# A change to a kernel

A Trainium2 kernel in raw Bass. Each change is traced through the code before it is run; then its result is given, and at the end why.

## The inputs

From the reference program:

~~~python
kernel_name = 'mk_macaron_d4_jaxref_r8_2a4abe'
~~~

The reference program's inputs, by name, type and shape:

~~~text
L0_attn_w: float32 [16, 256, 128]
L0_attn_Wq: float32 [128, 128]
L0_attn_Wk: float32 [128, 128]
L0_attn_Wv: float32 [128, 128]
L0_attn_Wr: float32 [128, 128]
L0_attn_u_bias: float32 [16, 8]
L0_attn_v_bias: float32 [16, 8]
L0_ffn_bn_gamma: float32 [128]
L0_ffn_bn_beta: float32 [128]
L0_ffn_w_q: float32 [2048, 128]
L0_ffn_keys_p: float32 [8, 32, 2, 128]
L0_ffn_down: float32 [8192, 128]
L0_ffn_up: float32 [8192, 128]
L1_attn_W_qkv: float32 [384, 128]
L1_attn_W_o: float32 [128, 128]
L1_ffn_wqkv: float32 [2, 128, 1536]
L1_ffn_q_scale: float32 [2, 64]
L1_ffn_k_scale: float32 [2, 64]
L1_ffn_wo: float32 [2, 512, 128]
L1_ffn_ln_g: float32 [2, 128]
L1_ffn_ln_b: float32 [2, 128]
L1_ffn_w1: float32 [2, 128, 682]
L1_ffn_b1: float32 [2, 682]
L1_ffn_w2: float32 [2, 341, 128]
L1_ffn_b2: float32 [2, 128]
L2_attn_W_q: float32 [128, 128]
L2_attn_W_k: float32 [128, 128]
L2_attn_W_v: float32 [128, 128]
L2_attn_b_q: float32 [128]
L2_attn_b_k: float32 [128]
L2_attn_b_v: float32 [128]
L2_ffn_router_w: float32 [128, 64]
L2_ffn_gate_w: float32 [64, 128, 64]
L2_ffn_up_w: float32 [64, 128, 64]
L2_ffn_down_w: float32 [64, 64, 128]
L2_ffn_shared_gate_w: float32 [128, 64]
L2_ffn_shared_up_w: float32 [128, 64]
L2_ffn_shared_down_w: float32 [64, 128]
L3_attn_latent_queries: float32 [1, 64, 16, 8]
L3_attn_W_k: float32 [128, 128]
L3_attn_W_v: float32 [128, 128]
L3_attn_W_g: float32 [1024, 128]
L3_attn_W_p: float32 [128, 128]
L3_ffn_w_gate: int32 [384, 128]
L3_ffn_w_up: int32 [384, 128]
L3_ffn_w_down: int32 [128, 384]
~~~

## The kernel

This version passes the check below. Parts that the changes do not touch are left out, as marked.

~~~python
from contextlib import ExitStack
import numpy as np
import concourse.bass as bass
from concourse import mybir
F32 = mybir.dt.float32
I32 = mybir.dt.int32
U32 = mybir.dt.uint32
ALU = mybir.AluOpType
ACT = mybir.ActivationFunctionType
AX = mybir.AxisListType.X
ds = bass.ds
P = 128
D = 128
NB = 16
L = 256
# ... lines 16 to 18 left out
BLK = 512
# ... lines 20 to 40 left out
def constants():
# ... lines 42 to 67 left out
    half = np.arange(0, 64, 2, dtype=f)
    inv = (1.0 / 10000.0 ** (half / f(64))).astype(f).astype(np.float64)
    base = ((half + 0.4 * 64) / (1.4 * 64)).astype(np.float64)
# ... lines 71 to 158 left out
def layer_norm(nc, tag, X, XN, ones_mean, eps, learned=None):
    with Phase(nc, tag) as ph:
# ... lines 161 to 163 left out
        at = [slice(s * BLK, (s + 1) * BLK) for s in range(NBLK)]
# ... lines 165 to 170 left out
        with nc.Block() as block:
# ... lines 172 to 212 left out
            def _(act):
# ... lines 214 to 216 left out
                for half in range(2):
                    part = range(half * NBLK // 2, (half + 1) * NBLK // 2)
# ... lines 219 to 229 left out
def full_attention(nc, tag, R, XN, A, W, ident):
    scale = D ** -0.5
    with Phase(nc, tag) as ph:
        xs = ph.sb("xs", [P, L])
        qT, kT = ph.sb("qT", [P, L]), ph.sb("kT", [P, L])
        V = ph.sb("V", [P, 2, D])
        S, E = ph.sb("S", [P, 2, L]), ph.sb("E", [P, 2, L])
        ET = ph.sb("ET", [P, 2, 2, P])
# ... lines 238 to 243 left out
        OT = ph.ps("OT", [P, 2, 512])
        names = ("loaded cleared staged projected v_made v_copied qk_ready scored shifted exped summed shared turned "
                 "turned_copied valued trip_done passed").split()
        sm = {n: ph.sem(n) for n in names}
        with nc.Block() as block:
# ... lines 249 to 258 left out
            def _(pe):
                pe.wait_ge(sm["loaded"], 64)
                with pe.Fori(0, NB) as b:
# ... lines 262 to 277 left out
                    for t in range(2):
                        pe.wait_ge(sm["turned_copied"], 2 * b + t + 1)
                        for c in range(2):
                            o = pe.matmul(OT[:, t, 0:P], V[:, c, :], ET[:, t, c, :], start=c == 0, stop=c == 1)
                        o.then_inc(sm["valued"], 1)
            @block.scalar
            def _(act):
                act.wait_ge(sm["loaded"], 64)
                with act.Fori(0, NB) as b:
# ... lines 287 to 291 left out
                    act.activation(V[:, :, :], VP[:, 0:L].rearrange("p (t c) -> p t c", t=2), ACT.Copy).then_inc(sm["v_copied"], 1)
# ... lines 293 to 296 left out
                    for t in range(2):
                        act.wait_ge(sm["turned"], 2 * b + t + 1)
                        act.activation(ET[:, t, :, :], TU[:, t, 0:L].rearrange("p (c q) -> p c q", c=2),
                                       ACT.Copy).then_inc(sm["turned_copied"], 1)
            @block.vector
            def _(dve):
# ... lines 303 to 305 left out
                with dve.Fori(0, NB) as b:
# ... lines 307 to 319 left out
                    dve.wait_ge(sm["valued"], 2 * b + 2)
                    at = R[:, seq].rearrange("p (t q) -> p t q", t=2)
                    dve.scalar_tensor_tensor(at, OT[:, :, 0:P], bias[:, 2:3], at, ALU.add, ALU.add).then_inc(sm["trip_done"], 1)
PART_OF_Q = (0, 0, 1, 0, 2, 1, 1, 2)
PART_OF_K = (0, 1, 0, 2, 0, 1, 2, 1)
def strip_attention(nc, tag, kind, R, XN, A, W, ident, shifted=None):
    rel = kind == "rel"
    NH, HD, G, WIN = 16, 8, 8, 384
    NW = 3 if rel else 2
    BF = mybir.dt.bfloat16
    scale = HD ** -0.5
    BEGIN, TAIL, PAIRS = G - 1, G - 1, NB * G
    NT = 1 if rel else 2
    blocks = [(0, 0), (1, 0), (0, 1), (1, 1)] if rel else [(0, 0), (1, 0), (1, 1)]
    keys = (lambda t: L) if rel else (lambda t: P * (t + 1))
    with Phase(nc, tag) as ph:
        xs = ph.sb("xs", [P, L])
        wq, wk, wv = (ph.sb(n, [P, P]) for n in ("wq", "wk", "wv"))
        spread = ph.sb("spread", [P, 2, 3, G, 2, 8, 8], BF)
        whole, rest1, rest2 = (ph.sb(n, [P, NW, L]) for n in ("whole", "rest1", "rest2"))
        part = ph.sb("part", [P, 2, 3, NW, L], BF)
        strips = ph.sb("strips", [P, G, NW, L + 2], BF)
        S, E = ph.sb("S", [P, 2, 2, 2, L]), ph.sb("E", [P, 2, 2, 2, L])
        least = ph.sb("least", [P, 2, 2, 2])
        ET = ph.sb("ET", [P, 2, 4, len(blocks), P])
        V = ph.sb("V", [P, 2, 2, NH, 32])
# ... lines 346 to 349 left out
        OT = ph.ps("OT", [P, 2, L])
        PJ, EX = ph.ps("PJ", [P, 512]), ph.ps("EX", [P, 512])
        if rel:
# ... lines 353 to 355 left out
            RP = ph.sb("RP", [P, G, 2 * L], BF)
# ... lines 357 to 364 left out
        names = ("loaded cleared prepared staged projected prepped crossed parts_made split spread_qk spread_v strips_qk "
                 "strips_v x_made x_kept scored shifted exped turned et_copied valued ot_kept backed recips normed o_turned o_copied "
                 "final added v_made v_copied rp_made rp_kept rp_split rp_spread rp_ready passed").split()
        sm = {n: ph.sem(n) for n in names}
        written = [[ph.sem(f"written{i}{t}") for t in range(2)] for i in range(2)] if rel else None
        landed = [[ph.sem(f"landed{i}{t}") for t in range(2)] for i in range(4)] if rel else None
        loads = 16 * (7 if rel else 8)
        def until(eng, sem, value):
            if not isinstance(value, int) or value > 0:
                eng.wait_ge(sem, value)
# ... lines 375 to 386 left out
        with nc.Block() as block:
            @block.sync
            def _(sp):
# ... lines 390 to 392 left out
                if not rel:
# ... lines 394 to 428 left out
            def _(pool):
                pool.memset(spread[:, :, :, :, :, :, :].rearrange("p w k g r c d -> p (w k g r c d)"), 0.0).then_inc(sm["prepared"], 1)
                pool.memset(strips[:, :, :, :], 0.0).then_inc(sm["cleared"], 1)
                pool.memset(V[:, :, :, :, :], 0.0).then_inc(sm["cleared"], 1)
                pool.wait_ge(sm["cleared"], 2)
                pool.memset(V[:, :, :, :, HD:HD + 1], 1.0).then_inc(sm["cleared"], 1)
                pool.wait_ge(sm["prepared"], 1)
                for w, parts_of in enumerate((PART_OF_Q, PART_OF_K)):
                    for c in range(8):
                        o = pool.tensor_copy(spread[:, w, parts_of[c], :, :, c, :],
                                             ident[:, :].rearrange("p (g r d) -> p g r d", g=G, r=2))
# ... lines 440 to 455 left out
                def split(n, par):
                    if not rel:
# ... lines 458 to 460 left out
                    if not isinstance(n, int) or n > 1:
                        pool.wait_ge(sm["spread_qk"], G * (n - 1))
                        if rel:
                            pool.wait_ge(sm["spread_v"], G * (n - 1))
# ... lines 465 to 467 left out
                if rel:
                    pool.wait_ge(sm["rp_kept"], 1)
                    pool.sem_inc(sm["passed"], 1)
                    two = (lambda x: x[:, 0:2, :].rearrange("p w n -> p (w n)"))
                    in_parts(sm["rp_split"], two(whole), (two(rest1), two(rest2)), [rpart[:, k, :] for k in range(3)], 0)
                    pool.wait_ge(sm["rp_split"], 5)
                stage(0)
                split(0, 0)
                stage(1)
                split(1, 1)
                with pool.Fori(0, NB // 2 - 1) as i:
                    for s in range(2):
                        stage(2 * i + s + 2)
                        split(2 * i + s + 2, s)
            @block.tensor
            def _(pe):
                pe.wait_ge(sm["loaded"], loads)
                pe.wait_ge(sm["prepared"], 2)
                pe.wait_ge(sm["cleared"], 3)
                if rel:
                    pe.matmul(EX[:, :], wr[:, :], emb[:, :], start=True, stop=True).then_inc(sm["rp_made"], 1)
                    pe.wait_ge(sm["rp_split"], 5)
                    for g in range(G):
                        if g >= 2:
                            pe.wait_ge(sm["rp_ready"], g - 1)
                        for n in range(3):
                            o = pe.matmul(XP[:, g % 2, :], spread[:, 1, n, g, :, :, :], rpart[:, n, :], start=n == 0, stop=n == 2)
                        o.then_inc(sm["rp_spread"], 1)
                    pe.wait_ge(sm["rp_ready"], G)
                def distance_rows(b, j, t):
                    if not rel or not exists(b, j):
                        return
                    p = 16 * b + j
                    if t == 0:
                        until(pe, sm["strips_v"], p + 1)
                    until(pe, sm["x_kept"], 2 * p + t)
                    g, own = j % G, P * (t + 1)
                    for at, first, n, row in ((0, 2 * L - own, own, t * P), (own, 0, WIN - own, t * P + 1)):
                        for h in range(2):
                            rows = slice(64 * h, 64 * h + 64)
                            o = pe.matmul(XP[:, h, at:at + n], strips[rows, g, 2, row:row + P], RP[rows, g, first:first + n],
                                          start=True, stop=True)
                    o.then_inc(sm["x_made"], 1)
                def scores(b, j):
                    if not exists(b, j):
                        return
                    p, g = 16 * b + j, j % G
                    until(pe, sm["strips_qk"], p + 1)
                    until(pe, sm["shifted"], 4 * p)
                    for t in range(2):
                        for h in range(2):
                            rows = slice(64 * h, 64 * h + 64)
                            o = pe.matmul(SC[:, h, t, 0:keys(t)], strips[rows, g, 0, t * P:(t + 1) * P],
                                          strips[rows, g, 1, 0:keys(t)], start=True, stop=True)
                    o.then_inc(sm["scored"], 1)
                def turn(b, j, h):
                    if not exists(b, j):
                        return
                    p = 16 * b + j
                    until(pe, sm["exped"], 4 * p + 2 * h + 2)
                    until(pe, sm["et_copied"], 2 * p + h + 1 - NT)
                    for i, (t, c) in enumerate(blocks):
                        o = pe.transpose(TU[:, h % NT, i, :], E[:, j % 2, h, t, c * P:(c + 1) * P], ident[:, :])
                    o.then_inc(sm["turned"], 1)
                def spread_out(b, j, which):
                    if not exists(b, j):
                        return
                    p, g, n = 16 * b + j, j % G, 2 * b + j // G
                    if which == "qk":
                        until(pe, sm["strips_v" if rel else "strips_qk"], p)
                        until(pe, sm["split"], 5 * n + 5)
                        for w in range(2):
                            for k in range(3):
                                o = pe.matmul(PJ[:, w * L:(w + 1) * L], spread[:, w, k, g, :, :, :], part[:, j // G % 2, k, w, :],
                                              start=k == 0, stop=k == 2)
                        o.then_inc(sm["spread_qk"], 1)
                    elif rel:
                        until(pe, sm["strips_qk"], p + 1)
                        for k in range(3):
                            o = pe.matmul(PJ[:, 0:L], spread[:, 0, k, g, :, :, :], part[:, j // G % 2, k, 2, :],
                                          start=k == 0, stop=k == 2)
                        o.then_inc(sm["spread_v"], 1)
                def values(b, j):
# ... lines 551 to 567 stand in the diff
                        o = pe.transpose(EX[:, q * P:(q + 1) * P], OTs[:, q, t * P:(t + 1) * P], ident[:, :])
                    o.then_inc(sm["backed"], 1)
                def project(n, left, right):
                    pe.matmul(EX[:, 0:L], left[:, :], xs[:, :], start=True, stop=True)
                    return pe.matmul(EX[:, L:2 * L], right[:, :], xs[:, :], start=True, stop=True)
                def make_values(n):
                    for t in range(2):
                        o = pe.matmul(EX[:, t * P:(t + 1) * P], xs[:, t * P:(t + 1) * P], wv[:, :], start=True, stop=True)
                    o.then_inc(sm["v_made"], 1)
                def turn_out(n):
                    for t in range(2):
                        o = pe.transpose(EX[:, t * P:(t + 1) * P], O[:, t, :, :], ident[:, :])
                    return o
                def extras(b, j):
                    g, n = j % G, 2 * b + j // G
                    if g == 7 and inside(b, n + 2):
                        until(pe, sm["staged"], n + 3)
                        until(pe, sm["v_copied"], n + 2)
                        project(n + 2, wq, wk).then_inc(sm["projected"], 1)
                    if g == 0 and inside(b, n + 1) and not rel:
                        until(pe, sm["parts_made"], 2 * n + 3)
                        project(n + 1, wqx, wkx).then_inc(sm["crossed"], 1)
                    if g in (2, 3) and inside(b, n - 1):
                        if g == 2:
                            until(pe, sm["ot_kept"], 2 * n)
                            if inside(b, n + 1):
                                until(pe, sm["prepped" if rel else "parts_made"], n + 2 if rel else 2 * n + 4)
                        until(pe, sm["normed"], 2 * n - 4 + g)
                        turn_back(n - 1, g - 2)
                    if g == 4 and inside(b, n - 1):
                        until(pe, sm["normed"], 2 * n)
                        turn_out(n - 1).then_inc(sm["final" if rel else "o_turned"], 1)
                    if g == 5 and inside(b, n - 1) and not rel:
                        until(pe, sm["o_copied"], n)
                        pe.matmul(EX[:, 0:L], wo[:, :], oT[:, :], start=True, stop=True).then_inc(sm["final"], 1)
                    if g == 6 and inside(b, n + 1):
                        until(pe, sm["prepped" if rel else "parts_made"], n + 2 if rel else 2 * n + 4)
                        until(pe, sm["added"], n + 1)
                        make_values(n + 1)
                def rel_step(b, j):
                    distance_rows(b, j + 3, 0)
# ... lines 609 to 616 stand in the diff
                    extras(b, j)
# ... lines 618 to 625 stand in the diff
                steps(pe, rel_step if rel else rope_step)
            @block.scalar
            def _(act):
                if rel:
                    for g in range(1, G, 2):
                        act.wait_ge(sm["rp_spread"], g + 1)
                        act.wait_ge(sm["rp_ready"], g)
                        act.activation(RP[:, g, :], XP[:, 1, :], ACT.Copy).then_inc(sm["rp_ready"], 1)
                def keep_rows(b, j, t):
                    if not rel or not exists(b, j):
                        return
                    until(act, sm["x_made"], 2 * (16 * b + j) + t + 1)
                    until(act, written[j % 2][t], 16 * (8 * b + j // 2))
# ... lines 639 to 645 stand in the diff
                    if exists(b, j):
                        until(act, sm["spread_qk"], 16 * b + j + 1)
                        act.activation(strips[:, j % G, 0:2, 0:L], PJ[:, :].rearrange("p (w n) -> p w n", w=2),
                                       ACT.Copy).then_inc(sm["strips_qk"], 1)
                def raise_up(b, j, h):
                    if not exists(b, j):
                        return
                    p = 16 * b + j
                    until(act, sm["turned"], 2 * (p - 1))
                    for t in range(2):
                        until(act, sm["shifted"], 4 * p + 2 * h + t + 1)
                        act.activation(E[:, j % 2, h, t, 0:keys(t)], S[:, j % 2, h, t, 0:keys(t)], ACT.Exp,
                                       bias=least[:, j % 2, h, t:t + 1], scale=-1.0).then_inc(sm["exped"], 1)
                def step(b, j):
                    g, n = j % G, 2 * b + j // G
                    keep_rows(b, j + 3, 0)
                    raise_up(b, j, 0)
                    keep_strips(b, j + 5)
                    keep_rows(b, j + 3, 1)
                    if not rel and g in (2, 6):
                        keep_out(b, n - (g == 2), int(g == 2))
                    if not rel and g == 5 and inside(b, n - 1):
                        until(act, sm["o_turned"], n)
# ... lines 669 to 675 stand in the diff
                steps(act, step)
            @block.vector
            def _(dve):
                dve.sem_inc(sm["added"], 1)
                dve.wait_ge(sm["loaded"], loads)
                if rel:
                    dve.wait_ge(sm["rp_made"], 1)
                    dve.tensor_copy(whole[:, 0:2, :], EX[:, :].rearrange("p (w n) -> p w n", w=2)).then_inc(sm["rp_kept"], 1)
                    for g in range(0, G, 2):
                        dve.wait_ge(sm["rp_spread"], g + 1)
                        if g > 0:
                            dve.wait_ge(sm["rp_ready"], g)
                        dve.tensor_copy(RP[:, g, :], XP[:, 0, :]).then_inc(sm["rp_ready"], 1)
                def shift(b, j, h):
                    if not exists(b, j):
                        return
                    p = 16 * b + j
                    if h == 0:
                        until(dve, sm["scored"], p + 1)
                        until(dve, sm["exped"], 4 * (p - 1))
                    for t in range(2):
                        if rel and h == 0:
                            dve.wait_ge(landed[j % 4][t], 16 * (4 * b + j // 4 + 1))
                        add = BD[:, j % 4, t, :, h] if rel else mask[:, t, 0:keys(t)]
                        dve.sem_inc(sm["passed"], 1)
                        dve.tensor_tensor_reduce(S[:, j % 2, h, t, 0:keys(t)], SC[:, h, t, 0:keys(t)], add, -scale, 3e38,
                                                 ALU.add, ALU.min, least[:, j % 2, h, t:t + 1]).then_inc(sm["shifted"], 1)
                def keep_turned(b, j, h):
# ... lines 704 to 710 stand in the diff
                        until(dve, sm["spread_v"], 16 * b + j + 1)
# ... lines 712 to 718 stand in the diff
                    rows = EX[:, :].rearrange("p (h c) -> p h c", h=NH)
                    until(dve, sm["backed"], 2 * n + t + 1)
                    until(dve, sm["final"], n)
                    dve.reciprocal(rec[:, t, :], rows[:, :, HD]).then_inc(sm["recips"], 1)
                    dve.wait_ge(sm["recips"], 2 * n + t + 1)
                    share = rec[:, t, :].rearrange("p (h o) -> p h o", o=1).broadcast_to([P, NH, HD])
                    dve.tensor_tensor(O[:, t, :, :], rows[:, :, 0:HD], share, ALU.mult).then_inc(sm["normed"], 1)
                def prepare(n):
                    until(dve, sm["projected"], n + 1)
                    until(dve, sm["split"], 5 * n)
                    dve.tensor_scalar(whole[:, 0, :], EX[:, 0:L], ub[:, 0:1], None, ALU.add)
                    dve.tensor_copy(whole[:, 1, :], EX[:, L:2 * L])
                    dve.tensor_scalar(whole[:, 2, :], EX[:, 0:L], vb[:, 0:1], None, ALU.add).then_inc(sm["prepped"], 1)
                def rotate(n, x):
                    until(dve, sm["projected" if x == 0 else "crossed"], n + 1)
                    until(dve, sm["prepped"], n)
                    table = rt[:, x, :].rearrange("p (o n) -> p o n", o=1).broadcast_to([P, 2, L])
                    dve.tensor_tensor(cross[:, x, :, :], EX[:, :].rearrange("p (w n) -> p w n", w=2), table,
                                      ALU.mult).then_inc(sm["parts_made"], 1)
                def residual(n):
                    until(dve, sm["final"], n + 1)
                    dve.tensor_tensor(R[:, ds(n * L, L)], EX[:, 0:L], R[:, ds(n * L, L)], ALU.add).then_inc(sm["added"], 1)
                def step(b, j):
                    g, n = j % G, 2 * b + j // G
                    shift(b, j, 0)
                    if not rel:
                        shift(b, j, 1)
                    if g in (2, 6) and rel:
                        keep_out(b, n - (g == 2), int(g == 2))
                    keep_turned(b, j - 1, 0)
                    if g == 0 and inside(b, n + 1):
                        if rel:
                            prepare(n + 1)
                        else:
                            rotate(n + 1, 0)
                    if g == 1 and inside(b, n + 1) and not rel:
                        rotate(n + 1, 1)
                    if g in (3, 4) and inside(b, n - 1):
                        normalize(n - 1, g - 3)
                    if g == (5 if rel else 6) and inside(b, n - 1):
                        residual(n - 1)
                    if rel:
                        shift(b, j, 1)
                    keep_turned(b, j - 1, 1)
                    keep_strips(b, j + 5)
                steps(dve, step)
def window_attention(nc, tag, R, A, W, ident):
    NH, HD, VW = 8, 64, 512
    BF = mybir.dt.bfloat16
    with Phase(nc, tag) as ph:
        xs = ph.sb("xs", [P, 2, L])
        wq, wk, wv = (ph.sb(n, [P, VW]) for n in ("wq", "wk", "wv"))
        wo = ph.sb("wo", [P, 4, D])
        tab = ph.sb("tab", [P, 2, 2, 2, HD])
        qs = ph.sb("qs", [P, 2, 2, HD])
        band = ph.sb("band", [P, 2, L])
        identb = ph.sb("identb", [P, P], BF)
        mask0, mask1 = ph.sb("mask0", [P, 4, P], BF), ph.sb("mask1", [P, 2, 192], BF)
        back = ph.sb("back", [P, 1])
        sq, m1, m2 = (ph.sb(n, [P, 2, NH, HD]) for n in ("sq", "m1", "m2"))
        ssum, clipped, log, inv, near, fine = (ph.sb(n, [P, 2, 2 * NH]) for n in ("ssum", "clipped", "log", "inv", "near", "fine"))
        qk = ph.sb("qk", [P, 2, 2, NH, HD])
        QKT = ph.sb("QKT", [P, 2, 4, L])
        E0, E1 = ph.sb("E0", [P, NH, P]), ph.sb("E1", [P, NH, L])
        nmax = ph.sb("nmax", [P, 16])
        ETa, ETb = ph.sb("ETa", [P, 4, P]), ph.sb("ETb", [P, 4, P])
        V = ph.sb("V", [P, 2, 2, NH, HD + 1])
        rec = ph.sb("rec", [P, 16])
        O = ph.sb("O", [P, 2, 4, 2, HD])
        oT = ph.sb("oT", [P, 4, L])
        PJ, S, TU, OV = (ph.ps(n, [P, 2, 512]) for n in ("PJ", "S", "TU", "OV"))
        names = ("loaded cleared tables back_set staged qk_made v_made squared m_made ssummed clipped logged inverted "
                 "doubled halved refined rotated qk_ready v_copied scored maxed exped turned0 turned1 copied0 "
                 "copied1 valued recips normed final added").split()
        sm = {n: ph.sem(n) for n in names}
        loads = 16 * 7
        LAST = NB - 1
        flat = (lambda ap: ap.rearrange("p w (h c) -> p w h c", c=HD))
        def first(n):
            return isinstance(n, int) and n == 0
        def last_one(n):
            return isinstance(n, int) and n == LAST
        def use(n, k):
            if first(n) and k == 0:
# ... lines 803 to 812 left out
        with nc.Block() as block:
# ... lines 814 to 823 left out
            def _(pool):
                pool.memset(xs[:, :, :], 0.0).then_inc(sm["cleared"], 1)
                pool.memset(E1[:, :, :], 0.0).then_inc(sm["cleared"], 1)
                pool.memset(V[:, :, :, :, :], 1.0).then_inc(sm["cleared"], 1)
# ... lines 828 to 840 left out
                def rotate(n, t, turned):
                    pool.wait_ge(sm["m_made"], 2 * n + t + 1)
                    if not first(n):
# ... lines 844 to 873 left out
            def _(pe):
# ... lines 875 to 882 left out
                def values(n, par):
                    pe.wait_ge(sm["squared"], 2 * n + 3)
                    for t in range(2):
                        last = pe.matmul(PJ[:, t, :], xs[:, par, t * P:(t + 1) * P], wv[:, :], start=True, stop=True)
                    last.then_inc(sm["v_made"], 1)
                def score(n, u):
                    if not (first(n) and u == 0):
# ... lines 890 to 902 left out
                def turn(bank, at, blocks):
                    if not (isinstance(at, int) and at == 0):
                        pe.wait_ge(sm[f"copied{bank}"], at)
                    for i, block_ in enumerate(blocks):
                        last = pe.transpose(TU[:, bank, i * P:(i + 1) * P], block_, ident[:, :])
                    last.then_inc(sm[f"turned{bank}"], 1)
                def turn_unit(n, u):
                    pe.wait_ge(sm["exped"], 3 * n + u + 1)
                    for k in range(2):
                        if u == 0:
                            blocks = [E0[:, 4 * k + i, :] for i in range(4)]
                        else:
                            blocks = [E1[:, 4 * (u - 1) + 2 * k + i // 2, i % 2 * P:(i % 2 + 1) * P] for i in range(4)]
                        turn(k, use(n, 2 * u), blocks)
# ... lines 917 to 932 left out
                def attend(n, par, u):
                    pe.wait_ge(sm["v_copied"], n + 1)
                    for k in range(2):
                        pe.wait_ge(sm[f"copied{k}"], use(n, 2 * u) + 1)
                        ET = (ETa, ETb)[k]
                        if u == 0:
                            for i in range(4):
                                last = pe.matmul(OV[:, k, i * 65:(i + 1) * 65], ET[:, i, :], V[:, par, 0, 2 * i + k, :],
                                                 start=True, stop=True)
                        else:
                            for g in range(2):
                                h = 2 * g + k
                                for c in range(2):
                                    last = pe.matmul(OV[:, u - 1, h * 65:(h + 1) * 65], ET[:, 2 * g + c, :],
                                                     V[:, par, c, 4 * (u - 1) + h, :], start=c == 0, stop=c == 1)
                    last.then_inc(sm["valued"], 1)
# ... lines 949 to 957 left out
                values(0, 0)
                turn_qk(0, 1, 1)
                def sequence(n, par):
# ... lines 961 to 967 left out
                    if not first(n):
# ... lines 969 to 973 left out
                    if not first(n):
# ... lines 975 to 985 left out
                    if not last_one(n):
                        values(n + 1, 1 - par)
                        turn_qk(n + 1, 1, use(n, 5))
                    if not first(n):
# ... lines 990 to 995 left out
            def _(act):
                act.preload_act_table_set("natural_log_exp_and_others")
                act.wait_ge(sm["back_set"], 1)
                def square(n, t):
                    act.wait_ge(sm["m_made"], 2 * n + t + 1)
                    if not (first(n) and t == 0):
                        act.wait_ge(sm["ssummed"], 2 * n + t)
                    act.activation(sq[:, :, :, :], flat(PJ[:, :, :]), ACT.Square).then_inc(sm["squared"], 1)
                def invert(n, t):
# ... lines 1005 to 1007 left out
                    if not first(n):
# ... lines 1009 to 1023 left out
                def copy_values(n, par):
                    act.wait_ge(sm["v_made"], n + 1)
                    act.activation(V[:, par, :, :, 0:HD], flat(PJ[:, :, :]), ACT.Copy).then_inc(sm["v_copied"], 1)
                def half(w, t):
# ... lines 1028 to 1033 left out
                copy(0, 0, half(1, 0))
# ... lines 1035 to 1037 left out
                copy(0, 1, half(1, 1))
                invert(1, 0)
                def sequence(n, par):
                    copy(0, use(n, 0), ETa[:, :, :])
                    exponentials(n, 1)
                    if not first(n):
# ... lines 1044 to 1048 left out
                    if not last_one(n):
                        invert(n + 1, 1)
                        copy(1, use(n, 3), half(0, 0))
                        copy(0, use(n, 3), half(1, 0))
                        square(n + 2, 0)
                    copy(0, use(n, 4), ETa[:, :, :])
                    if not last_one(n):
                        exponentials(n + 1, 0)
                        copy(0, use(n, 5), half(1, 1))
# ... lines 1058 to 1062 left out
            def _(dve):
                dve.wait_ge(sm["tables"], 9)
                def multiply(n, t):
                    dve.wait_ge(sm["qk_made"], 2 * n + t + 1)
                    if not (first(n) and t == 0):
# ... lines 1068 to 1074 left out
                def sum_squares(n, t):
# ... lines 1076 to 1078 left out
                    if not first(n):
                        dve.wait_ge(sm["refined"], 2 * n + t - 1)
                    dve.tensor_scalar(clipped[:, t, :], ssum[:, t, :], 1e-24, None, ALU.max).then_inc(sm["clipped"], 1)
                def refine(n, t):
# ... lines 1083 to 1087 left out
                    if not first(n):
# ... lines 1089 to 1100 left out
                def normalize(n, u):
                    dve.wait_ge(sm["valued"], 3 * n + u + 1)
# ... lines 1103 to 1135 left out
                def sequence(n, par):
# ... lines 1137 to 1141 left out
                    if not first(n):
# ... lines 1143 to 1148 left out
                    if not first(n):
# ... lines 1150 to 1164 left out
def gated_ffn(nc, tag, kind, R, XN, W):
# ... lines 1166 to 1170 left out
    with Phase(nc, tag) as ph:
# ... lines 1172 to 1174 left out
        G, UP = ph.ps("G", [P, 2, BLK]), ph.ps("UP", [P, 2, BLK])
        OUT = ph.ps("OUT", [P, U, BLK])
        names = "loaded weights_ready gate_made up_made gated hidden out_made trip_done".split()
        sm = {n: ph.sem(n) for n in names}
# ... lines 1179 to 1184 left out
        with nc.Block() as block:
# ... lines 1186 to 1201 left out
            def _(pe):
# ... lines 1203 to 1205 left out
                with pe.Fori(0, NBLK // U) as g:
# ... lines 1207 to 1213 left out
                    for k in range(U * NC):
# ... lines 1215 to 1219 left out
                        pe.matmul(G[0:width[c], k % 2, :], wg[:, cols], x, start=True, stop=True).then_inc(sm["gate_made"], 1)
# ... lines 1221 to 1225 left out
            def _(act):
                act.wait_ge(sm["loaded"], loads)
                with act.Fori(0, NBLK // U) as g:
                    act.wait_ge(sm["trip_done"], g + 1)
                    for k in range(U * NC):
# ... lines 1231 to 1235 left out
                        if gelu:
                            act.activation(gate_on[0:w, k % 2, :], G[0:w, k % 2, :], ACT.Gelu,
                                           bias=bg[0:w, c:c + 1]).then_inc(sm["gated"], 1)
                        else:
                            act.activation(gate_on[0:w, k % 2, :], G[0:w, k % 2, :], ACT.Silu).then_inc(sm["gated"], 1)
# ... lines 1241 to 1277 left out
def latent_attention(nc, tag, X, XN, A, W, ident):
    scale = 8 ** -0.5
    NP_ = 8
    with Phase(nc, tag) as ph:
# ... lines 1282 to 1289 left out
        V = ph.sb("V", [P, P])
# ... lines 1291 to 1302 left out
        sm = {n: ph.sem(n) for n in names}
# ... lines 1304 to 1307 left out
        with nc.Block() as block:
# ... lines 1309 to 1331 left out
            def _(pe):
# ... lines 1333 to 1358 left out
                with pe.Fori(0, NB) as b:
# ... lines 1360 to 1368 left out
                    for i in range(NP_):
                        o = pe.matmul(SC[:, i // 4, (i % 4) * P:(i % 4 + 1) * P], prT[:, i, :], V[:, :], start=True, stop=True)
# ... lines 1371 to 1393 left out
            def _(act):
                def copy_values(n):
                    act.wait_ge(sm["v_made"], n + 1)
                    act.activation(V[:, :], PV[:, 0:P], ACT.Copy).then_inc(sm["v_copied"], 1)
# ... lines 1398 to 1482 left out
def product_key_experts(nc, tag, X, XN, A, W, ident, eps):
    NH, NK, E = 8, 32, 1024
# ... lines 1485 to 1509 left out
        sm = {n: ph.sem(n) for n in names}
# ... lines 1511 to 1687 left out
        before = ph.sb("before", [P, 2, NE])
# ... lines 1689 to 1691 left out
        sm = {n: ph.sem(n) for n in names}
# ... lines 1693 to 1809 left out
        sm = {n: ph.sem(n) for n in names}
# ... lines 1811 to 1879 left out
        sm = {n: ph.sem(n) for n in names}
# ... lines 1881 to 1971 left out
        sm = {n: ph.sem(n) for n in names}
# ... lines 1973 to 2042 left out
def build(nc, a, out):
# ... lines 2044 to 2046 left out
    with ExitStack() as ctx:
# ... lines 2048 to 2092 left out
        strip_attention(nc, "l0att", "rel", X, XN, C, pick("L0_attn_", q="Wq", k="Wk", v="Wv", r="Wr", u="u_bias", v_bias="v_bias"),
# ... lines 2094 to 2110 left out
def laid_out(inputs):
    w = {n: np.asarray(v) for n, v in inputs.items()}
    a = {"L0_attn_w": w["L0_attn_w"]}
    def crossed(m, half):
        return m.reshape(-1, 2, half, m.shape[-1])[:, ::-1].reshape(m.shape)
# ... lines 2116 to 2160 left out
~~~

## The check

Each version is built for the chip and then run in the instruction-level simulator with its race detector on. The run must end, and the outputs must be finite and agree with the reference within bounds. A version can fail by a data race, a semaphore race, a deadlock, NaN or inf, wrong values, a read of memory that it has not written, or a refusal by the build. The simulator fills memory that was never written with NaN and refuses most reads of bytes that still belong to an earlier tile.

## Change 1, to the kernel above

~~~diff
--- before.py
+++ after.py
@@ -551,17 +551,17 @@
                     if not exists(b, j):
                         return
                     g, n = j % G, 2 * b + j // G
-                    if g in (1, 5):
+                    if g in (0, 4):
                         until(pe, sm["ot_kept"], 2 * n + g // 4)
-                    if g == 1:
+                    if g == 0:
                         until(pe, sm["v_copied"], n + 1)
                     until(pe, sm["et_copied"], 2 * (16 * b + j) + 2)
                     for c in range(2):
                         first = 0 if rel or c == 0 else P
-                        for h in range(4):
-                            i = blocks.index((first // P, c))
-                            o = pe.matmul(OT[32 * h:32 * h + 32, g // 2 % 2, first:L], V[:, j // G % 2, c, 2 * g - 2 + h, :],
-                                          ET[:, j // 2 % 2, h, i:i + 2 - first // P, :], start=c == 0, stop=c == 1)
+                        for h in range(2):
+                            i, at = blocks.index((first // P, c)), 64 * (j % 2) + 32 * h
+                            o = pe.matmul(OT[at:at + 32, g // 2 % 2, first:L], V[:, j // G % 2, c, 2 * g + h, :],
+                                          ET[:, j // 2 % 2, 2 * (j % 2) + h, i:i + 2 - first // P, :], start=c == 0, stop=c == 1)
                     o.then_inc(sm["valued"], 1)
                 def turn_back(n, t):
                     for q in range(4):
@@ -609,8 +609,7 @@
                     spread_out(b, j + 5, "qk")
                     turn(b, j - 1, 0)
                     distance_rows(b, j + 3, 1)
-                    if j % 2 == 1:
-                        values(b, j - 2)
+                    values(b, j - 2)
                     turn(b, j - 1, 1)
                     scores(b, j + 1)
                     spread_out(b, j + 5, "v")
@@ -618,8 +617,7 @@
                 def rope_step(b, j):
                     turn(b, j - 1, 0)
                     turn(b, j - 1, 1)
-                    if j % 2 == 1:
-                        values(b, j - 2)
+                    values(b, j - 2)
                     scores(b, j + 1)
                     spread_out(b, j + 5, "qk")
                     extras(b, j)
@@ -639,7 +637,7 @@
                     act.activation(XS[:, j % 2, t, :, :].rearrange("p c h -> p h c"), XP[:, :, 0:WIN], ACT.Copy).then_inc(sm["x_kept"], 1)
                 def keep_out(b, n, half):
                     if inside(b, n):
-                        until(act, sm["valued"], 4 * n + 2 * half + 2)
+                        until(act, sm["valued"], 8 * n + 4 * half + 4)
                         until(act, sm["backed"], 2 * n)
                         act.activation(OTs[:, 2 * half:2 * half + 2, :], OT[:, :, :], ACT.Copy).then_inc(sm["ot_kept"], 1)
                 def keep_strips(b, j):
@@ -669,7 +667,7 @@
                         act.activation(oT[:, :], EX[:, 0:L], ACT.Copy).then_inc(sm["o_copied"], 1)
                     if g == 7 and inside(b, n + 1):
                         until(act, sm["v_made"], n + 2)
-                        until(act, sm["valued"], 4 * n + 2)
+                        until(act, sm["valued"], 8 * n + 4)
                         act.activation(V[:, (j // G + 1) % 2, :, :, 0:HD],
                                        EX[:, 0:L].rearrange("p (c h d) -> p c h d", c=2, h=NH), ACT.Copy).then_inc(sm["v_copied"], 1)
                     raise_up(b, j, 1)
@@ -704,7 +702,7 @@
                     if exists(b, j):
                         p = 16 * b + j
                         until(dve, sm["turned"], 2 * p + h + 1)
-                        until(dve, sm["valued"], 8 * b + j // 2 - 1)
+                        until(dve, sm["valued"], 16 * b + j - 3)
                         dve.tensor_copy(ET[:, j // 2 % 2, 2 * (j % 2) + h, :, :], TU[:, h % NT, 0:len(blocks), :]).then_inc(sm["et_copied"], 1)
                 def keep_strips(b, j):
                     if rel and exists(b, j):
@@ -712,7 +710,7 @@
                         dve.tensor_copy(strips[:, j % G, 2, 0:L], PJ[:, 0:L]).then_inc(sm["strips_v"], 1)
                 def keep_out(b, n, half):
                     if inside(b, n):
-                        until(dve, sm["valued"], 4 * n + 2 * half + 2)
+                        until(dve, sm["valued"], 8 * n + 4 * half + 4)
                         until(dve, sm["backed"], 2 * n)
                         dve.tensor_copy(OTs[:, 2 * half:2 * half + 2, :], OT[:, :, :]).then_inc(sm["ot_kept"], 1)
                 def normalize(n, t):
~~~

### Trace

1. The diff, hunk by hunk.
 - `values`: runs per pair `j` instead of per odd `j`. It writes 2 heads, not 4, into `OT` rows `64 * (j % 2) + 32 * h`. It reads `V` heads `2 * g + h` and `ET` entries `2 * (j % 2) + h`. Its `ot_kept` wait moves from g 1, 5 to g 0, 4, and its `v_copied` wait from g 1 to g 0.
 - `rel_step` and `rope_step`: `values(b, j - 2)` is called on every step, at the same place in the order.
 - ACT `keep_out`: `valued` target 8n + 4half + 4 (was 4n + 2half + 2).
 - ACT `V` copy at g == 7: target 8n + 4.
 - DVE `keep_turned`: target 16b + j - 3.
 - DVE `keep_out`: as the ACT one.

2. Do the new indices cover the same heads? Formerly g = 1 gave heads 0..3 at rows 0, 32, 64, 96. Now g = 0 gives heads 0, 1 at rows 0, 32 and g = 1 gives heads 2, 3 at rows 64, 96, both in half `g // 2 % 2` = 0. For g = 6, 7: heads 12..15, half 1. `ET` entry `2 * (j % 2) + h` matches what `keep_turned` writes. The mapping is the same.

3. Does `start` now clear a live group? `OT` is 2 x 256 fp32, 2 KiB, one bank. The Trainium skill's PSUM page says the first matmul of a group clears bits over the bank times the quadrants written, without touching data. Each head owns one quadrant, and its c = 0 and c = 1 matmuls fall inside one call. The other half of the bank holds finished sums only. In rope, c = 1 writes columns P..L, which c = 0 already wrote with the bit set, so it accumulates. Nothing is lost.

4. Are the `valued` counts right? One increment per pair makes `valued` 8n + g + 1 after pair g.
 - `keep_out` half 0 needs pairs 0..3, so 8n + 4. Half 1 needs 8n + 8. Both match.
 - The `V` copy for n + 1 overwrites the buffer of n - 1, whose readers end at 8n; 8n + 4 covers that.
 - `keep_turned` for pair p overwrites the slot of pair p - 4, whose reader brings `valued` to p - 3. That is 16b + j - 3.

 The ordering of data accesses holds.

5. Are the `OT` reuse waits sufficient? At g = 0 the wait is 2n, so both halves of n - 1 are out. At g = 4 it is 2n + 1, so half 0 of n is out. This is sufficient against the reader in `keep_out`, and it keeps PE off the bank while that reader is active, since pairs 4n onward wait for it.

6. Can the earlier waits be met in the rel form? Take step j = 6, n = 0: PE reaches `values(b, 4)`, g = 4, and waits for `ot_kept` >= 1. The increment is in DVE step 6, `keep_out(b, n, 0)`, after `shift(b, j, 0)`. That shift needs `scored` 7, from `scores(b, 6)` in PE step 5, plus `exped` 20 from ACT through pair 4, and `landed` rows begun three steps before. `keep_out` needs `valued` 4, from pair 3 in PE step 5. Up to `keep_out`, DVE waits on nothing that PE issues later in step 6. On ACT, `keep_strips(b, 11)` waits for `spread_qk` 12, and `rel_step` issues `spread_out(b, j + 5, "qk")` before `values`. The rel form moves on. At g = 2, `keep_out(b, n - 1, 1)` likewise stands right after `shift(b, j, 0)` and needs `valued` 8n, from PE step g = 1.

7. Can they be met in the rope form? There `keep_out` is on ACT. The order in PE step j is:
 `turn(b, j - 1, 0)`, `turn(b, j - 1, 1)`, `values(b, j - 2)`, `scores(b, j + 1)`, `spread_out(b, j + 5, "qk")`.
 The order in ACT step j is:
 `keep_rows` (returns at once), `raise_up(b, j, 0)`, `keep_strips(b, j + 5)`, then `if not rel and g in (2, 6): keep_out(...)`.
 Take b = 0, j = 6, g = 6, n = 0:
 - PE: `values(0, 4)` has g = 4, so `until(pe, sm["ot_kept"], 1)`. In rope the only increment of `ot_kept` is ACT's `keep_out`. At g = 2 of n = 0 the call is for n = -1, which `inside` is there to exclude, so the count is 0. The increment comes in ACT step 6.
 - ACT: before that `keep_out` stands `keep_strips(0, 11)`, with `until(act, sm["spread_qk"], 12)`.
 - The twelfth `spread_qk` increment belongs to `spread_out(0, 11, "qk")`, which is in PE step 6, behind `values(0, 4)`.

 PE waits for ACT's `keep_out`; ACT waits, ahead of it, for PE's later `spread_out`. That is a cycle.

8. Could something open the cycle? Could the twelfth spread come earlier? `spread_out` runs once per pair, and step j supplies pair j + 5, so pairs 0..4 come from the start of `steps` (left out) and pair 11 from step 6. Both queues execute their waits in program order. The Trainium skill lets TensorE pull weight loads ahead, but matmuls start in program order, so `spread_out` cannot pass the blocked matmul. Could pair 11 be absent? It is an ordinary pair of the 128. Before the change `values` met g = 5 at step 7, one step after `keep_out` of step 6, so the queues did not face each other.

9. Does the g = 2 case repeat it? For n = 1, j = 10, `values(0, 8)` waits for `ot_kept` 2, from ACT step 10 behind `keep_strips(0, 15)`, which needs `spread_qk` 16 from the end of PE step 10. The cycle is the same.

10. Is the rope form used? The printed call in `build` is "rel"; the other calls are left out. The function carries a whole second form (`rope_step`, `rotate`, `wqx`), and `laid_out` prepares crossed weights, which points to a call.

11. Weighing: indices, counts and accumulation bits agree, and the rel form runs through. The rope form stops at step 6 on every schedule, since both waits are fixed by program order. The forecast is a hang in the rope call of the strip attention.

Verdict before the run: it deadlocks (chance of passing: 4 in 100).

### Result

The version deadlocked.

~~~text
DeadlockException: Deadlock detected!
simulate(): machine quiescent with 7 timeline(s) still parked — deadlock:
  Core 0: ACT waits for PE, PE waits for ACT.
  The program has branches, so an instruction said to be still to come may never run.
  Core 0: ACT is stuck at I-12968 (Activation, kernel.py:646): l1att_spread_qk (Sem109) is 11 and must be >= 12. PE I-11780 (Matmult, kernel.py:541) would add 1, but comes 16 instructions after I-11762, where PE is stuck; 20 more instructions would add to it.
  Core 0: PE is stuck at I-11762 (EventSemaphore, just before kernel.py:563): l1att_ot_kept (Sem121) is 0 and must be >= 1. ACT I-12970 (Activation, kernel.py:642) would add 1, but comes 1 instruction after I-12968, where ACT is stuck; 7 more instructions would add to it.
  Core 0: SP is stuck at I-14382 (EventSemaphore, just after kernel.py:94): barrier_Pool_Activation_PE_DVE_SP_release (Sem97) is 0 and must be >= 1. PL I-14385 (EventSemaphore, just before kernel.py:37) would add 4, but comes 43 instructions after I-11444, where PL is stuck; 55 more instructions would add to it.
  Core 0: DVE is stuck at I-26145 (FusedRegOps, just before kernel.py:699): l1att_scored (Sem115) is 7 and must be >= 8. PE I-11772 (Matmult, kernel.py:520) would add 1, but comes 9 instructions after I-11762, where PE is stuck; 24 more instructions would add to it.
  ... the rest is left out
~~~

## Trying a fix

Step 7 found it, with step 9 as its repeat: ACT's `l1att_spread_qk` 11 against 12 is `keep_strips(0, 11)`; PE's `l1att_ot_kept` 0 against 1 is `values(0, 4)`. `rope_step` must issue the spread before `values`, as `rel_step` already does; that one move mends both g values.

~~~diff
--- before.py
+++ after.py
@@ -618,7 +618,7 @@
                     turn(b, j - 1, 0)
                     turn(b, j - 1, 1)
-                    values(b, j - 2)
                     scores(b, j + 1)
                     spread_out(b, j + 5, "qk")
+                    values(b, j - 2)
                     extras(b, j)
                 steps(pe, rel_step if rel else rope_step)
~~~

In step 6 PE now supplies `spread_qk` 12 before it waits for `ot_kept` 1, so ACT reaches `keep_out`, whose `valued` 4 came from step 5. The moved `scores` needs `shifted` 28 from DVE step 6, which needs only `valued` 2 by then. Counts stay the same and `OT`, `SC` and `PJ` are separate tensors. The left-out prologue and tail of `steps`, and a fault hidden later in the rope form, are the remaining risks. Chance of passing: 92 in 100.

The patched version passed the check.

The run confirms that the rope form finishes and that the counts hold; it does not cover a chip, where the patched version was not run. The patch cures the fault, adds no wait and gives up only the place of `values` ahead of `scores` and `spread_out`; ACT's order in `step` was another possible place to mend. "needs only `valued` 2 by then" is false: `shifted` 28 has `keep_turned(b, 4, 1)` before it, so `valued` 1, besides `scored` 7 and `exped` 20.

## Why change 1 failed

The rule is that of two in-order queues: an increment that one queue needs must not stand behind a wait that only the other queue's later work can meet. It comes from the code and the message. Before the change, the g = 5 call came a step after ACT's `keep_out`, and that step protected it. A chip would hang too (not run): the Trainium skill's PSUM page calls ScalarE's queue strict FIFO, and its TensorE page has matmuls start in program order.

The trace in hindsight. The verdict was right, by the real cause, and step 7 decided it. One number is false, in step 5: "pairs 4n onward wait for it". The half-0 `keep_out` of n holds back pairs 8n + 4 onward, and the half-1 one pairs 8n + 8 onward; the step's conclusion stands. Step 8 took pairs 0..4 from the left-out `steps`; the count of 11 (pairs 0 to 10) agrees with that. Step 10 inferred a rope call from left-out lines; the prefix `l1att` shows a second call, and ACT as the engine that adds `ot_kept` there settles that it is the rope form. Step 9's second cycle, at j = 10, was never reached in the failing run; the patched version runs past that place.

To carry over. When a change moves a consumer earlier, check the wait it meets first against where the other queue issues that increment, and whether an earlier instruction there waits on something the consumer's own queue issues later; do it for each form of a shared function.
